# A change to a kernel

A Trainium2 kernel in raw Bass. Each change is traced through the code before it is run; then its result is given, and at the end why.

## The inputs

From the reference program:

~~~python
kernel_name = 'mk_conv_attn_hybrid_d2_conv_nchw512_r2_15d6fb'
~~~

The reference program's inputs, by name, type and shape:

~~~text
x: float32 [4, 256, 32, 32]
L0_conv_Wq: float32 [32, 256]
L0_conv_bq: float32 [32]
L0_conv_Wk: float32 [32, 256]
L0_conv_bk: float32 [32]
L0_conv_Wv: float32 [256, 256]
L0_conv_bv: float32 [256]
L0_conv_alpha: float32 [1]
L1_attn_proxy: float32 [16, 256]
L1_ffn_gate_w: float32 [8, 256]
L1_ffn_w1: float32 [8, 256, 1024]
L1_ffn_b1: float32 [8, 1024]
L1_ffn_w2: float32 [8, 1024, 256]
L1_ffn_b2: float32 [8, 256]
~~~

## The kernel

This version passes the check below. Parts that the changes do not touch are left out, as marked.

~~~python
from contextlib import ExitStack
import concourse.bass as bass
from concourse import mybir
from concourse.alu_op_type import AluOpType as ALU
F32 = mybir.dt.float32
F32R = mybir.dt.float32r
BF16 = mybir.dt.bfloat16
I32 = mybir.dt.int32
U32 = mybir.dt.uint32
ACT = mybir.ActivationFunctionType
AX = mybir.AxisListType
P = 128
B, C, N = 4, 256, 1024
KT = C // P
IT = N // P
NT = B * IT
TOK = B * N
MID = 32
HALF = 512
NP = 16
E, F = 8, 1024
EXT = NP + E
CW = C + EXT
VW = CW + EXT
XW = C + E
REST = IT // 2
FT = F // P
CAP = TOK
PAIR = 2 * P
PAIRS = 2 * TOK // PAIR + E - 1
USUAL = 2 * TOK // PAIR + E // 2
COLS = (E * CAP + E * PAIR) // P
CELLS = E * CAP // P
PAD = PAIR
WROW = 2 * KT * F + 2 * FT * C
W2AT = 2 * KT * F
LN_EPS = 1e-5
CREDIT = 2
def done(i):
    return i + (CREDIT + 1)
def wait_apart(eng, sem, value):
    eng.wait_ge(sem, value)
    eng.nop(nofuse=True)
# ... lines 44 to 52 left out
class Tokens:
# ... lines 54 to 70 left out
    def products(self, pool, fixed, lo, hi, n):
# ... lines 72 to 75 left out
        def wide(x, w):
            return x.unsqueeze(2).to_broadcast([P, m, w])
        def each(x, w):
            return x.unsqueeze(1).to_broadcast([P, m, w])
        pool.wait_ge(self.mv_d, n + 1)
        pool.tensor_tensor(shift, self.mv[:, lo:hi, 0], fixed.minus_one[:, :].to_broadcast([P, m]), ALU.mult)
        pool.tensor_tensor(inv, self.mv[:, lo:hi, 1], fixed.eps[:, :].to_broadcast([P, m]), ALU.add).then_inc(self.inv_step, 1)
        pool.wait_ge(self.inv_step, n * 6 + 1)
        pool.tensor_tensor(inv, inv, fixed.minus_half[:, :].to_broadcast([P, m]), ALU.pow).then_inc(self.inv_step, 1)
        pool.wait_ge(self.inv_step, n * 6 + 2)
        pool.tensor_tensor(shift, shift, inv, ALU.mult).then_inc(self.inv_step, 1)
        pool.tensor_tensor(prods, prods, wide(inv, NP), ALU.mult)
        pool.wait_ge(self.inv_step, n * 6 + 3)
        pool.tensor_tensor(spare, each(self.sums[:, 0:NP], NP), wide(shift, NP), ALU.mult).then_inc(self.inv_step, 1)
        pool.tensor_tensor(gated, each(self.sums[:, NP:EXT], E), wide(shift, E), ALU.mult)
        pool.wait_ge(self.inv_step, n * 6 + 4)
        pool.tensor_tensor(prods, prods, spare, ALU.add).then_inc(self.prods_d, 1)
        pool.wait_ge(self.prods_d, n + 1)
        pool.tensor_tensor(spare[:, :, 0:E], gates, wide(inv, E), ALU.mult).then_inc(self.inv_step, 1)
        pool.wait_ge(self.inv_step, n * 6 + 5)
        pool.tensor_tensor(gated, gated, spare[:, :, 0:E], ALU.add).then_inc(self.inv_step, 1)
    def softmax_in(self, dve, lo, hi, n):
        m = hi - lo
# ... lines 99 to 109 left out
    def softmax_out(self, dve, lo, hi, n):
        m = hi - lo
        weights, total = self.weights[:, lo:hi, :], self.total[:, 0:m]
        dve.wait_ge(self.exp_d, n + 1)
        dve.tensor_reduce(total, weights, AX.X, ALU.add).then_inc(self.total_d, 1)
        dve.wait_ge(self.total_d, n * 2 + 1)
        dve.reciprocal(total, total).then_inc(self.total_d, 1)
        dve.wait_ge(self.total_d, n * 2 + 2)
        dve.tensor_tensor(weights, weights, total.unsqueeze(2).to_broadcast([P, m, NP]), ALU.mult).then_inc(self.weights_d, 1)
BATCHES = ((0, NT - IT), (NT - IT, NT - REST), (NT - REST, NT))
def chunk_of(x, c):
    return x.rearrange("p (b c) d -> p b c d", b=B)[:, :, bass.ds(c, 1), :].rearrange("p b a d -> p b (a d)")
def chunk_tiles(tok, c):
    return chunk_of(tok.t[:, :, :], c)[:, :, 0:C]
def build(nc, x_ch, x_tok, wqk3, bqk3, wv_t, wv, bv, bv_t, alpha, proxy_t, gate_t, w1, b1_t, w2, b2, out):
    wsplit = nc.dram_tensor("wsplit", [E, P, WROW], F32, kind="Internal").ap()
    normed = nc.dram_tensor("normed", [TOK + PAD, XW], F32, kind="Internal").ap()
    with ExitStack() as outer:
        def sem(name):
            return outer.enter_context(nc.semaphore(name))
        def keep(name, shape, dt=F32):
            return outer.enter_context(nc.sbuf_tensor(name, shape, dt))
# ... lines 132 to 145 left out
def stage_a(nc, sem, tok, wbuf, ident, fixed, xraw, wsplit, normed, proxy_t, gate_t,
            x_ch, x_tok, wqk3, bqk3, wv_t, wv, bv, bv_t, alpha, w1, w2):
    with ExitStack() as ctx:
        def sb(name, shape, dt=F32):
            return ctx.enter_context(nc.sbuf_tensor(name, shape, dt))
# ... lines 151 to 174 left out
        ps_sc = ctx.enter_context(nc.psum_tensor("ps_sc", [P, N], F32))
        ps_pt = [ctx.enter_context(nc.psum_tensor(f"ps_pt{i}", [P, N], F32)) for i in range(2)]
        ps_o = ctx.enter_context(nc.psum_tensor("ps_o", [P, 2, HALF], F32))
# ... lines 178 to 197 left out
        def _(sp):
            sp.dma_start(wv_nat, wv.rearrange("(k p) m -> p k m", p=P)).then_inc(ext_in, 16)
            sp.dma_start(wv_raw[:, :, CW:CW + NP], proxy_t.rearrange("(k p) n -> p k n", p=P)).then_inc(ext_in, 16)
            sp.dma_start(wv_raw[:, :, CW + NP:VW], gate_t.rearrange("(k p) n -> p k n", p=P)).then_inc(ext_in, 16)
            sp.dma_start(bv_col, bv_t).then_inc(ext_in, 16)
            for kind in range(2):
                sp.dma_start(wq_raw[:, kind], wqk3[kind].rearrange("(k p) m -> p k m", p=P)).then_inc(wqk_in, 16)
            sp.dma_start(bqk[:, :], bqk3).then_inc(consts, 16)
            sp.dma_start(wv_raw[:, :, 0:C], wv_t.rearrange("(k p) m -> p k m", p=P)).then_inc(consts, 16)
            sp.dma_start(bvb[:, 0, 0:C], bv.partition_broadcast(P)).then_inc(consts, 16)
            sp.dma_start(alb[:, :], alpha.partition_broadcast(P)).then_inc(consts, 16)
            sp.wait_ge(x_in, 16)
            sp.wait_ge(consts, 64)
            sp.dma_start(tok.t[:, :, 0:C], x_tok.rearrange("(g p) c -> p g c", p=P)).then_inc(tok_in, 16)
            def load(e, part):
                src = (w1, w2)[part][bass.ds(e, 1)].rearrange("a (k p) f -> p (a k) f", p=P)
                dst = wraw[:, part].rearrange("p (k f) -> p k f", k=(KT, FT)[part])
                sp.dma_start(dst, src).then_inc(w_in[part], 16)
            def store(i, par, part):
                at = slice(part * W2AT, (part + 1) * W2AT)
                sp.dma_start(wsplit[bass.ds(i + 2, 1)].rearrange("a p w -> (a p) w")[:, at],
                             wbuf[:, par, at].bitcast(F32)).then_inc(w_out[par][part], 16)
            def store_first_layer(e):
                sp.dma_start(wsplit[e, :, 0:W2AT], wbuf[:, e, 0:W2AT].bitcast(F32)).then_inc(w_out[e][0], 16)
            load(2, 0)
            sp.wait_ge(wsm_ok, 2)
            sp.wait_ge(padding_out, 16)
            load(2, 1)
            with sp.Fori(0, E // 2 - 1) as h:
                for par in range(2):
                    for part in range(2):
                        wait_apart(sp, w_lo, done((h * 2 + par) * 2 + part))
                        load((h * 2 + (par + 3)) % E, part)
                        store(h * 2 + par, par, part)
            for part in range(2):
                wait_apart(sp, w_lo, done((E - 2) * 2 + part))
                load(1, part)
                if part == 0:
                    store_first_layer(0)
            wait_apart(sp, w_lo, done((E - 1) * 2))
            store_first_layer(1)
            for par in range(2):
                sp.wait_ge(w_out[par][0], 16 * (E // 2 + 1))
                sp.wait_ge(w_out[par][1], 16 * (E // 2))
        @block.gpsimd
        def _(pool):
            pool.sem_inc(w_lo, CREDIT)
            pool.sem_inc(v_ok, CREDIT)
            for s in w_out[0] + w_out[1]:
                pool.sem_inc(s, 16)
            pool.memset(ones, 1.0).then_inc(ones_ok, 1)
            pool.memset(ident[:, :], 0.0).then_inc(ident0, 1)
            pool.wait_ge(ident0, 1)
            pool.affine_select(out=ident[:, :], in_=ident[:, :], compare_op=ALU.not_equal, fill=1.0,
                               base=0, pattern=[[-1, P]], channel_multiplier=1).then_inc(ident_ok, 1)
            pool.memset(zero_row, 0.0).then_inc(zero_ok, 1)
            pool.memset(fixed.minus_half[:, :], -0.5).then_inc(norm_set, 1)
            pool.memset(fixed.minus_one[:, :], -1.0).then_inc(norm_set, 1)
            pool.memset(fixed.eps[:, :], LN_EPS).then_inc(norm_set, 1)
            pool.wait_ge(zero_ok, 1)
            pool.dma_start(normed[TOK:TOK + PAD, :].rearrange("(h p) c -> p h c", p=P), zero_row).then_inc(padding_out, 16)
            pool.wait_ge(norm_set, 3)
            def image(b, more):
                mine = tok.t[:, bass.ds(b * IT, IT), C:CW]
                for ch in range(4):
                    js = slice(2 * ch, 2 * ch + 2)
                    pool.wait_ge(v_hi, done(b * 4 + ch))
                    pool.tensor_copy(mine[:, js, :], vf[:, ch % 2, :, CW:VW])
                    pool.tensor_tensor(vl[:, js, :], vf[:, ch % 2, :, 0:CW], vh[:, js, :].bitcast(F32),
                                       ALU.subtract).then_inc(v_ok, 1)
                for par in range(2):
                    for part in range(2):
                        if more and (par, part) == (0, 1):
                            pool.wait_ge(x_hi, b + 3)
                            pool.tensor_tensor(xl[:, :, :], xraw[:, :, :], xh[:, :, :].bitcast(F32),
                                               ALU.subtract).then_inc(x_split, 1)
                        pool.wait_ge(w_hi, (b * 4 + (par * 2 + part + 1)) * 2)
                        at, n = part * W2AT, W2AT // 2
                        pool.tensor_tensor(wbuf[:, par, at + n:at + 2 * n], wraw[:, part],
                                           wbuf[:, par, at:at + n].bitcast(F32), ALU.subtract).then_inc(w_lo, 1)
                        if not more and par == 0:
                            tok.products(pool, fixed, *BATCHES[part], part)
            images(pool, image)
            pool.wait_ge(padding_out, 16)
# ... lines 282 to 358 left out
        def _(dve):
# ... lines 360 to 389 left out
            def image(b, more):
                def full_v(ch):
# ... lines 392 to 394 left out
                    dve.tensor_tensor(vf[:, ch % 2], src[:, :, 0:VW], bvb[:, :, :].to_broadcast([P, 2, VW]),
                                      ALU.add).then_inc(v_full, 1)
                def max_tile(it):
                    dve.wait_ge(scored, done(b * IT + it))
# ... lines 399 to 426 left out
                for it in range(IT):
# ... lines 428 to 437 left out
                    dve.wait_ge(recip, done(g))
                    dve.tensor_tensor(scale[:, col], scale[:, col], alb[:, :], ALU.mult).then_inc(scaled, 1)
                    dve.wait_ge(scaled, done(g))
                    if it == 0:
# ... lines 442 to 444 left out
                    dve.wait_ge(summed, done(g))
                    mine = tok.t[:, bass.ds(g, 1), :].rearrange("p a c -> p (a c)")
                    dve.scalar_tensor_tensor(out=mine, in0=ps_o[:, h, 0:CW], scalar=scale[:, col], in1=mine,
                                             op0=ALU.mult, op1=ALU.add).then_inc(added, 1)
                    if more and it == IT - 2:
                        stack(b + 1, 0)
# ... lines 451 to 551 left out
def stage_b(nc, sem, tok, wbuf, wsplit, ident, fixed, xn, tabs, bias1, bias2, records, normed, b1_t, b2, out):
    with ExitStack() as ctx:
        def sb(name, shape, dt=F32):
            return ctx.enter_context(nc.sbuf_tensor(name, shape, dt))
        def ps(name, shape):
            return ctx.enter_context(nc.psum_tensor(name, shape, F32))
        KB = 2 * B
        STRIDE = P + 2 * NP
        causal, before, ones = sb("causal", [P, P]), sb("before", [P, P], BF16), sb("ones", [P, P], BF16)
        expert_id, place0, tile_id = sb("expert_id", [P, E]), sb("place0", [P, E]), sb("tile_id", [P, PAIRS])
        lane_id, column_id = sb("lane_id", [P, P], BF16), sb("column_id", [P, CELLS], BF16)
        part_id, tile_no = sb("part_id", [P, 1]), sb("tile_no", [P, B])
        padding_id, nothing = sb("padding_id", [P, CELLS]), sb("nothing", [P, 2 * CELLS], BF16)
        prod_in, weight_in = sb("prod_in", [P, B, 2 * NP]), sb("weight_in", [P, B, 2 * NP])
# ... lines 566 to 574 left out
        top, top_id = sb("top", [P, B, 8]), sb("top_id", [P, B, 8], U32)
        top_f = sb("top_f", [P, B, 2])
        hot = sb("hot", [P, 2, 2, B, E])
        chose = sb("chose", [P, 2, B, E], BF16)
        counts_m = sb("counts_m", [P, E], BF16)
        newly = sb("newly", [P, 2, E])
        rank = sb("rank", [P, B, E])
        hot_rank = sb("hot_rank", [P, 2, B, E])
        place_f, place_i = sb("place_f", [P, KB]), sb("place_i", [P, KB], I32)
        spot_i, spot = sb("spot_i", [P, 2, KB], I32), sb("spot", [P, 2, KB])
        gap, gap_exp, gap_den = sb("gap", [P, B]), sb("gap_exp", [P, B]), sb("gap_den", [P, B])
        share, hot_share = sb("share", [P, 2, B]), sb("hot_share", [P, 2, B, E])
        lane_tile = sb("lane_tile", [P, 2, KB, P], BF16)
        lane_part, cell = sb("lane_part", [P, 2, KB, P], BF16), sb("cell", [P, 2, KB, CELLS], BF16)
        empty, number = sb("empty", [P, CELLS]), sb("number", [P, CELLS])
        count_i, tiles_i = sb("count_i", [P, E], I32), sb("tiles_i", [P, E], I32)
        n_tiles, ends = sb("n_tiles", [P, E]), sb("ends", [P, E])
        past, picked = sb("past", [P, PAIRS, E]), sb("picked", [P, PAIRS, E])
        passed, starts, first = sb("passed", [P, PAIRS]), sb("starts", [P, PAIRS]), sb("first", [P, PAIRS])
        expert, expert_i = sb("expert", [P, PAIRS]), sb("expert_i", [P, PAIRS], I32)
        ps_out = ps("ps_out", [P, B, HALF])
        ps_a, ps_state = ps("ps_a", [P, HALF]), ps("ps_state", [P, HALF])
        ps_turn, ps_rec = ps("ps_turn", [P, HALF]), ps("ps_rec", [P, 2 * CELLS])
        ps_rank = ps_turn[:, 2 * P:2 * P + B * E]
        ps_count = ps_a[:, 0:E]
        def sems(names):
            return [sem("b_" + n) for n in names.split()]
        const0, routing_set, zeroed, second_in, biases_in = sems("const0 routing_set zeroed second_in biases_in")
        prep_d, turn_mm, turned_d, x1_d = sems("prepared turn_mm turned x_normed")
        a_mm, state_mm, out_mm, rank_mm, rec_mm = sems("a_mm state_mm out_mm rank_mm rec_mm")
        attn_d, state_d, tok_d, stat2_d, mv2_d, raw_d, mg_d = sems("attn state tok stats2 mean_var2 raw_logit mean_gate")
        logit_d, top_d, gap_d, topid_d, topf_d, hot_d, chose_d, rank_d = sems(
            "logit top gap top_id top_f hot chose rank")
        var2_d, inv2_d, shift2_d, gap2_d, gexp_d, den_d, w1_d, w2_d, hs_d, combined = sems(
            "var2 inv_std2 shift2 gap2 gap_exp gap_den share1 share2 hot_share combined")
        newly_d, count_d, hotrank_d, placef_d, placei_d, spoti_d, spot_d = sems(
            "newly count hot_rank place_f place_i spot_i spot")
        lane_d, tile_d, cell_d = sems("lane tile_no cell")
        x2_d, tok_out = sems("x2 tok_out")
        x2_out = sems("x2_out0 x2_out1")
        counted, table_step, decode_step = sems("counted table_step decode_step")
        CH = IT
        def exists(c):
            return not isinstance(c, int) or 0 <= c < CH
        def middle_and_end(eng, body):
            with eng.Fori(0, CH // 2 - 2) as k:
                for j in range(2):
                    body(k * 2 + (2 + j), j)
            for i in range(CH - 2, CH + 2):
                body(i, i % 2)
        block = ctx.enter_context(nc.Block())
        out_v = out[0:TOK, :].rearrange("(b c p) d -> c p b d", b=B, p=P)
        normed_v = normed[0:TOK, :].rearrange("(b c p) d -> c p b d", b=B, p=P)
        @block.sync
        def _(sp):
            sp.dma_start(wbuf[:, 1, 0:W2AT].bitcast(F32), wsplit[0, :, 0:W2AT]).then_inc(second_in, 16)
            sp.dma_start(bias1[:, :, :], b1_t).then_inc(biases_in, 16)
            sp.dma_start(bias2[:, :, :].rearrange("p e c -> p (e c)"),
                         b2.rearrange("e c -> (e c)").partition_broadcast(P)).then_inc(biases_in, 16)
            def body(i, par):
                if exists(i - 1):
                    wait_apart(sp, combined, done(i - 1))
                    wait_apart(sp, x2_d, done(i - 1))
                    sp.dma_start(normed_v[bass.ds(i - 1, 1)].rearrange("a p b d -> p (a b) d"), x2[:, 1 - par]).then_inc(x2_out[1 - par], 16)
                if exists(i):
                    wait_apart(sp, tok_d, done(i))
                    sp.dma_start(out_v[bass.ds(i, 1)].rearrange("a p b d -> p (a b) d"),
                                 chunk_tiles(tok, i)).then_inc(tok_out, 16)
            for i in range(0, 2):
                body(i, i % 2)
            middle_and_end(sp, body)
            sp.wait_ge(tok_out, 16 * CH)
            for s in x2_out:
                sp.wait_ge(s, 8 * CH)
            sp.wait_ge(biases_in, 32)
            sp.wait_ge(second_in, 16)
        @block.gpsimd
        def _(pool):
            for s in (prep_d, var2_d, inv2_d, shift2_d, gap2_d, w2_d, hs_d, combined, newly_d, count_d, lane_d, tile_d):
                pool.sem_inc(s, CREDIT)
            def prepare(c, par):
                pool.wait_ge(turn_mm, done(c - 1))
                pool.wait_ge(state_mm, done(c - 2))
                pool.wait_ge(out_mm, done(c - 2))
                pool.wait_ge(x1_d, done(c - 2))
                if isinstance(c, int):
                    pool.wait_ge(tok.weights_d, 2 if c < REST else 3)
                else:
                    pool.wait_ge(tok.weights_d, 3)
                prods = chunk_of(tok.t[:, :, :], c)[:, :, C:C + NP]
                pool.tensor_copy(prod_in[:, :, 0:NP], prods)
                pool.tensor_copy(weight_in[:, :, 0:NP], chunk_of(tok.weights[:, :, :], c))
                pool.tensor_copy(prod[:, par].rearrange("p (b n) -> p b n", b=B)[:, :, 0:NP], prods)
                pool.tensor_copy(xn[:, par, :, C:XW], chunk_of(tok.gated[:, :, :], c))
                pool.tensor_copy(inv_shift[:, par], tok.inv_shift[:, :, :].rearrange("p s (b c) -> p s b c", b=B)[
                    :, :, :, bass.ds(c, 1)].rearrange("p s b a -> p s (b a)")).then_inc(prep_d, 1)
            def relative_gap(c):
                pool.wait_ge(gap_d, done(c))
                pool.wait_ge(inv2_d, done(c))
                pool.tensor_tensor(gap[:, :], gap[:, :], inv2[:, :], ALU.mult).then_inc(gap2_d, 1)
            def count(c, par):
                pool.wait_ge(chose_d, done(c))
                pool.tensor_tensor(newly[:, :, :], chose[:, par, 0:2], chose[:, par, 2:4], ALU.add).then_inc(newly_d, 1)
                pool.wait_ge(newly_d, done(c * 2))
                pool.tensor_tensor(newly[:, 0, :], newly[:, 0, :], newly[:, 1, :], ALU.add).then_inc(newly_d, 1)
                pool.wait_ge(newly_d, done(c * 2 + 1))
                pool.wait_ge(rank_mm, done(c))
                pool.tensor_tensor(counts_m[:, :], counts_m[:, :], newly[:, 0, :], ALU.add).then_inc(count_d, 1)
            def combine(c, par):
                pool.wait_ge(w1_d, done(c))
                pool.tensor_tensor(share[:, 1, :], gap_exp[:, :], share[:, 0, :], ALU.mult).then_inc(w2_d, 1)
                pool.wait_ge(w2_d, done(c))
                pool.tensor_tensor(hot_share[:, :, :, :], hot[:, par], share[:, :, :].unsqueeze(3).to_broadcast([P, 2, B, E]),
                                   ALU.mult).then_inc(hs_d, 1)
                pool.wait_ge(hs_d, done(c))
                if exists(c - 2):
                    pool.wait_ge(x2_out[par], (c - par) * 8)
                pool.tensor_tensor(x2[:, par, :, C:XW], hot_share[:, 0], hot_share[:, 1], ALU.add).then_inc(combined, 1)
            def mark_lanes(c, par):
                wait_apart(pool, spot_d, done(c))
                wait_apart(pool, rec_mm, done(c - 2))
                lanes = lane_id[:, :]
                for k in range(2):
                    for b in range(B):
                        mine = spot[:, 0, k * B + b:k * B + b + 1]
                        pool.tensor_scalar(lane_tile[:, par, k * B + b, :], lanes, mine, tile_no[:, b:b + 1],
                                           ALU.is_equal, ALU.mult)
                        last = pool.tensor_scalar(lane_part[:, par, k * B + b, :], lanes, mine, part_id[:, 0:1],
                                                  ALU.is_equal, ALU.mult)
                last.then_inc(lane_d, 1)
                wait_apart(pool, lane_d, done(c))
                pool.tensor_scalar(tile_no[:, :], tile_no[:, :], 1.0, None, ALU.add).then_inc(tile_d, 1)
                pool.wait_ge(tile_d, done(c))
            def normalise(c):
                pool.wait_ge(mv2_d, done(c))
                pool.wait_ge(x2_d, done(c - 1))
                pool.tensor_tensor(shift2[:, :], mv2[:, :, 0], fixed.minus_one[:, :].to_broadcast([P, B]), ALU.mult)
                pool.tensor_tensor(inv2[:, :], mv2[:, :, 1], fixed.eps[:, :].to_broadcast([P, B]), ALU.add).then_inc(var2_d, 1)
                pool.wait_ge(var2_d, done(c))
                pool.tensor_tensor(inv2[:, :], inv2[:, :], fixed.minus_half[:, :].to_broadcast([P, B]), ALU.pow).then_inc(inv2_d, 1)
                pool.wait_ge(inv2_d, done(c))
                pool.tensor_tensor(shift2[:, :], shift2[:, :], inv2[:, :], ALU.mult).then_inc(shift2_d, 1)
            def body(i, par):
                if exists(i - 1):
                    relative_gap(i - 1)
                if exists(i + 2):
                    prepare(i + 2, par)
                if exists(i - 1):
                    combine(i - 1, 1 - par)
                    count(i - 1, 1 - par)
                    mark_lanes(i - 1, 1 - par)
                if exists(i):
                    normalise(i)
            pool.memset(prod_in[:, :, :], 0.0)
            pool.memset(weight_in[:, :, :], 0.0).then_inc(const0, 1)
            pool.wait_ge(const0, 1)
            pool.wait_ge(zeroed, 1)
            body(-2, 0)
            pool.memset(causal[:, :], 1.0).then_inc(const0, 1)
            pool.memset(before[:, :], 1.0).then_inc(const0, 1)
            pool.memset(ones[:, :], 1.0)
            pool.wait_ge(const0, 3)
            pool.affine_select(out=causal[:, :], in_=causal[:, :], compare_op=ALU.is_ge, fill=0.0, base=0,
                               pattern=[[1, P]], channel_multiplier=-1).then_inc(routing_set, 1)
            pool.affine_select(out=before[:, :], in_=before[:, :], compare_op=ALU.is_gt, fill=0.0, base=0,
                               pattern=[[1, P]], channel_multiplier=-1)
            for dst, pattern, base, channel in (
                    (expert_id[:, :], [[1, E]], 0, 0), (place0[:, :], [[CAP, E]], 0, 0), (tile_id[:, :], [[1, PAIRS]], 0, 0),
                    (lane_id[:, :], [[1, P]], 0, 0), (column_id[:, :], [[1, CELLS]], 0, 0), (part_id[:, :], [[0, 1]], 0, 1),
                    (tile_no[:, :], [[IT, B]], 1, 0),
                    (padding_id[:, :], [[0, CELLS // 2], [P, 2]], TOK + P, 1)):
                pool.iota(dst, pattern=pattern, base=base, channel_multiplier=channel, allow_small_or_imprecise_dtypes=True)
            pool.iota(records[:, CELLS:COLS], pattern=[[0, (COLS - CELLS) // 2], [P, 2]], base=TOK, channel_multiplier=1
                      ).then_inc(routing_set, 1)
            pool.wait_ge(routing_set, 2)
            tok.products(pool, fixed, *BATCHES[2], 2)
            for i in range(-1, 2):
                body(i, i % 2)
            middle_and_end(pool, body)
        @block.scalar
        def _(act):
            for s in (turned_d, x1_d, gexp_d, x2_d):
                act.sem_inc(s, CREDIT)
            def apply(dst, tiles, inv_std, shift):
                for b in range(B):
                    last = act.activation(dst[:, b, 0:C], tiles[:, b, :], ACT.Identity, bias=shift[:, b:b + 1],
                                          scale=inv_std[:, b:b + 1])
                return last
            def first_norm(c, par):
                act.wait_ge(prep_d, done(c))
                act.wait_ge(out_mm, done(c - 2))
                act.wait_ge(state_mm, done(c - 2))
                apply(xn[:, par], chunk_tiles(tok, c), inv_shift[:, par, 0], inv_shift[:, par, 1]).then_inc(x1_d, 1)
            def second_norm(c, par):
                act.wait_ge(shift2_d, done(c))
                act.wait_ge(tok_d, done(c))
                if exists(c - 2):
                    act.wait_ge(x2_out[par], (c - par) * 8)
                apply(x2[:, par], chunk_tiles(tok, c), inv2, shift2).then_inc(x2_d, 1)
            def evacuate_turned(c, par):
                act.wait_ge(turn_mm, done(c))
                act.wait_ge(out_mm, done(c - 2))
                act.activation(prod_t[:, par], ps_turn[:, 0:P], ACT.Copy)
                for b in range(B):
                    rows = slice(b * 2 * NP, b * 2 * NP + NP)
                    last = act.activation(weight_t[rows, par, b, :], ps_turn[rows, P:2 * P], ACT.Copy)
                last.then_inc(turned_d, 1)
            def body(i, par):
                if exists(i - 1):
                    act.wait_ge(gap2_d, done(i - 1))
                    act.activation(gap_exp[:, :], gap[:, :], ACT.Exp).then_inc(gexp_d, 1)
                if exists(i + 2):
                    first_norm(i + 2, par)
                if exists(i - 1):
                    second_norm(i - 1, 1 - par)
                if exists(i + 2):
                    evacuate_turned(i + 2, par)
            act.wait_ge(zeroed, 2)
            body(-2, 0)
            body(-1, 1)
            tok.exponential(act, *BATCHES[2], 2)
            for i in range(0, 2):
                body(i, i % 2)
            middle_and_end(act, body)
        @block.vector
        def _(dve):
            for s in (attn_d, state_d, tok_d, stat2_d, mv2_d, raw_d, mg_d, logit_d, top_d, gap_d, topid_d, topf_d,
                      hot_d, chose_d, rank_d, den_d, w1_d, hotrank_d, placef_d, placei_d, spoti_d,
                      spot_d, cell_d):
                dve.sem_inc(s, CREDIT)
            def mask(c):
                dve.wait_ge(a_mm, done(c))
                dve.tensor_tensor(attn[:, :, :], ps_a[:, :].rearrange("p (b t) -> p b t", b=B),
                                  causal[:, :].unsqueeze(1).to_broadcast([P, B, P]), ALU.mult).then_inc(attn_d, 1)
            def grow_state(c, par):
                dve.wait_ge(state_mm, done(c))
                dve.wait_ge(out_mm, done(c - 1))
                dve.wait_ge(state_d, done(c - 1))
                dve.tensor_tensor(state[:, 1 - par], ps_state[:, 0:XW], state[:, par], ALU.add).then_inc(state_d, 1)
            def add_out(c):
                dve.wait_ge(out_mm, done(c))
                dve.tensor_tensor(raw_logit[:, :, :], ps_out[:, :, C:XW], chunk_of(tok.t[:, :, :], c)[:, :, C + NP:CW],
                                  ALU.add).then_inc(raw_d, 1)
                dve.tensor_tensor(chunk_tiles(tok, c), ps_out[:, :, 0:C], chunk_tiles(tok, c), ALU.add).then_inc(tok_d, 1)
            def read_rank(c):
                dve.wait_ge(rank_mm, done(c))
                dve.tensor_tensor(rank[:, :, :], ps_rank.rearrange("p (b e) -> p b e", b=B),
                                  place0[:, :].unsqueeze(1).to_broadcast([P, B, E]), ALU.add).then_inc(rank_d, 1)
            def statistics(c):
                dve.wait_ge(shift2_d, done(c - 1))
                wait_apart(dve, tok_d, done(c))
                for b in range(B):
                    last = dve.bn_stats(stat2[:, b, :], chunk_tiles(tok, c)[:, b, :])
                last.then_inc(stat2_d, 1)
            def mean_var(c):
                wait_apart(dve, stat2_d, done(c))
                for b in range(B):
                    last = dve.bn_aggr(mv2[:, b, :], stat2[:, b, :])
                last.then_inc(mv2_d, 1)
            def logits(c):
                dve.wait_ge(mv2_d, done(c))
                dve.tensor_tensor(mean_gate[:, :, :], tok.sums[:, NP:EXT].unsqueeze(1).to_broadcast([P, B, E]),
                                  mv2[:, :, 0:1].to_broadcast([P, B, E]), ALU.mult).then_inc(mg_d, 1)
                dve.wait_ge(mg_d, done(c))
                dve.tensor_tensor(logit[:, :, :], raw_logit[:, :, :], mean_gate[:, :, :], ALU.subtract).then_inc(logit_d, 1)
            def first_share(c):
                dve.wait_ge(gexp_d, done(c))
                dve.wait_ge(combined, done(c - 1))
                dve.tensor_scalar(gap_den[:, :], gap_exp[:, :], 1.0, None, ALU.add).then_inc(den_d, 1)
                dve.wait_ge(den_d, done(c))
                dve.reciprocal(share[:, 0, :], gap_den[:, :]).then_inc(w1_d, 1)
            def choose(c):
                wait_apart(dve, logit_d, done(c))
                for b in range(B):
                    last = dve.max(top[:, b, :], logit[:, b, :])
                last.then_inc(top_d, 1)
                dve.wait_ge(top_d, done(c))
                dve.wait_ge(gexp_d, done(c - 1))
                dve.tensor_tensor(gap[:, :], top[:, :, 1], top[:, :, 0], ALU.subtract).then_inc(gap_d, 1)
                for b in range(B):
                    last = dve.max_index(top_id[:, b, :], top[:, b, :], logit[:, b, :])
                last.then_inc(topid_d, 1)
            def rank_chosen(c, par):
                dve.wait_ge(rank_d, done(c))
                dve.tensor_tensor(hot_rank[:, :, :, :], hot[:, par], rank[:, :, :].unsqueeze(1).to_broadcast([P, 2, B, E]),
                                  ALU.mult).then_inc(hotrank_d, 1)
            def find_places(c):
                dve.wait_ge(hotrank_d, done(c))
                dve.tensor_reduce(place_f[:, :], hot_rank[:, :, :, :].rearrange("p k b e -> p (k b) e"), AX.X, ALU.add
                                  ).then_inc(placef_d, 1)
            def whole_places(c):
                dve.wait_ge(placef_d, done(c))
                dve.tensor_copy(place_i[:, :], place_f[:, :]).then_inc(placei_d, 1)
            def find_spots(c):
                dve.wait_ge(placei_d, done(c))
                dve.tensor_scalar(spot_i[:, 0, :], place_i[:, :], P - 1, None, ALU.bitwise_and)
                dve.tensor_scalar(spot_i[:, 1, :], place_i[:, :], P.bit_length() - 1, None, ALU.arith_shift_right
                                  ).then_inc(spoti_d, 1)
            def real_spots(c):
                dve.wait_ge(spoti_d, done(c))
                dve.wait_ge(lane_d, done(c - 1))
                dve.tensor_copy(spot[:, :, :], spot_i[:, :, :]).then_inc(spot_d, 1)
            def mark_cells(c, par):
                dve.wait_ge(spot_d, done(c))
                dve.wait_ge(rec_mm, done(c - 2))
                for kb in range(KB):
                    last = dve.tensor_scalar(cell[:, par, kb, :], column_id[:, :], spot[:, 1, kb:kb + 1], None, ALU.is_equal)
                last.then_inc(cell_d, 1)
            def mark(c, par):
                dve.wait_ge(topid_d, done(c))
                dve.tensor_copy(top_f[:, :, :], top_id[:, :, 0:2]).then_inc(topf_d, 1)
                dve.wait_ge(topf_d, done(c))
                for k in range(2):
                    last = dve.tensor_tensor(hot[:, par, k], expert_id[:, :].unsqueeze(1).to_broadcast([P, B, E]),
                                             top_f[:, :, k:k + 1].to_broadcast([P, B, E]), ALU.is_equal)
                last.then_inc(hot_d, 1)
                dve.wait_ge(hot_d, done(c))
                dve.tensor_tensor(chose[:, par], hot[:, par, 0], hot[:, par, 1], ALU.add).then_inc(chose_d, 1)
            def body(i, par):
                if exists(i):
                    add_out(i)
                if exists(i - 1):
                    read_rank(i - 1)
                if exists(i):
                    statistics(i)
                if exists(i - 1):
                    rank_chosen(i - 1, 1 - par)
                if exists(i + 1):
                    mask(i + 1)
                if exists(i - 1):
                    find_places(i - 1)
                if exists(i):
                    mean_var(i)
                if exists(i - 1):
                    whole_places(i - 1)
                if exists(i):
                    logits(i)
                if exists(i - 1):
                    find_spots(i - 1)
                    first_share(i - 1)
                if exists(i + 1):
                    grow_state(i + 1, 1 - par)
                if exists(i - 1):
                    real_spots(i - 1)
                if exists(i):
                    choose(i)
                    mark(i, par)
                if exists(i - 1):
                    mark_cells(i - 1, 1 - par)
            def make_table():
                n = 0
                def then(instruction):
                    nonlocal n
                    n += 1
                    instruction.then_inc(table_step, 1)
                    dve.wait_ge(table_step, n)
                def per_pair(x):
                    return x.unsqueeze(1).to_broadcast([P, PAIRS, E])
                dve.wait_ge(counted, 1)
                then(dve.tensor_scalar(count_i[:, :], ps_count, float(PAIR - 1), None, ALU.add))
                then(dve.tensor_scalar(tiles_i[:, :], count_i[:, :], PAIR.bit_length() - 1, None, ALU.arith_shift_right))
                then(dve.tensor_scalar(n_tiles[:, :], tiles_i[:, :], 1.0, None, ALU.max))
                then(dve.tensor_tensor_scan(ends[:, :], ones[:, 0:E], n_tiles[:, :], 0.0, ALU.mult, ALU.add))
                dve.tensor_copy(tabs[:, T_TOTAL, 0:1], ends[:, E - 1:E])
                then(dve.tensor_tensor(past[:, :, :], tile_id[:, :].unsqueeze(2).to_broadcast([P, PAIRS, E]),
                                       per_pair(ends[:, :]), ALU.is_ge))
                then(dve.tensor_reduce(passed[:, :], past[:, :, :], AX.X, ALU.add))
                then(dve.tensor_tensor(picked[:, :, :], past[:, :, :], per_pair(n_tiles[:, :]), ALU.mult))
                then(dve.tensor_reduce(starts[:, :], picked[:, :, :], AX.X, ALU.add))
                then(dve.tensor_tensor(starts[:, :], tile_id[:, :], starts[:, :], ALU.subtract))
                then(dve.tensor_scalar(starts[:, :], starts[:, :], float(PAIR // P), None, ALU.mult))
                then(dve.scalar_tensor_tensor(out=tabs[:, T_COLUMN, :], in0=passed[:, :], scalar=float(CAP // P),
                                              in1=starts[:, :], op0=ALU.mult, op1=ALU.add))
                then(dve.tensor_scalar(expert[:, :], passed[:, :], float(E - 1), None, ALU.min))
                dve.tensor_copy(tabs[:, T_EXPERT, :], expert[:, :])
                dve.tensor_scalar(tabs[:, T_NEXT, :], expert[:, :], 1.0, float(E - 1), ALU.add, ALU.min)
                dve.memset(tabs[:, T_FIRST, 0:1], 0)
                dve.tensor_tensor(first[:, 1:PAIRS], expert[:, 1:PAIRS], expert[:, 0:PAIRS - 1], ALU.is_gt)
                dve.memset(tabs[:, T_CHANGED, 0:1], 0)
                dve.tensor_scalar(tabs[:, T_CHANGED, 1:2], expert[:, 1:2], 0.0, None, ALU.is_gt)
                dve.tensor_tensor(tabs[:, T_CHANGED, 2:PAIRS], expert[:, 2:PAIRS], expert[:, 0:PAIRS - 2], ALU.is_gt)
                then(dve.tensor_copy(expert_i[:, :], expert[:, :]))
                dve.tensor_scalar(tabs[:, T_BUFFER, :], expert_i[:, :], 1, None, ALU.bitwise_and)
                then(dve.scalar_tensor_tensor(out=tabs[:, T_FIRST, 1:PAIRS], in0=expert[:, 1:PAIRS], scalar=float(E - 1),
                                              in1=first[:, 1:PAIRS], op0=ALU.is_lt, op1=ALU.mult))
            def decode():
                def then(instruction, n):
                    instruction.then_inc(decode_step, 1)
                    dve.wait_ge(decode_step, n)
                dve.wait_ge(rec_mm, done(CH - 1))
                then(dve.tensor_copy(number[:, :], ps_rec[:, CELLS:2 * CELLS]), 1)
                dve.scalar_tensor_tensor(out=empty[:, :], in0=ps_rec[:, 0:CELLS], scalar=0.0, in1=padding_id[:, :],
                                         op0=ALU.is_equal, op1=ALU.mult)
                then(dve.scalar_tensor_tensor(out=number[:, :], in0=ps_rec[:, 0:CELLS], scalar=float(P), in1=number[:, :],
                                              op0=ALU.mult, op1=ALU.add), 2)
                then(dve.scalar_tensor_tensor(out=records[:, 0:CELLS], in0=number[:, :], scalar=float(P), in1=empty[:, :],
                                              op0=ALU.subtract, op1=ALU.add), 3)
            dve.memset(prod[:, :, :], 0.0)
            dve.memset(weight_t[:, :, :, :], 0.0).then_inc(zeroed, 1)
# ... lines 974 to 987 left out
        def _(pe):
            for s in (turn_mm, a_mm, state_mm, out_mm, rank_mm, rec_mm):
                pe.sem_inc(s, CREDIT)
            def turn(c):
                pe.wait_ge(prep_d, done(c))
                pe.wait_ge(turned_d, done(c - 1))
                if exists(c - 3):
# ... lines 995 to 1017 left out
            def rank_choices(c, par):
                pe.wait_ge(chose_d, done(c))
                pe.wait_ge(count_d, done(c - 1))
                if exists(c + 2):
                    pe.wait_ge(turned_d, done(c + 2))
                mine = chose[:, par]
                pe.matmul(ps_rank, before[:, :], mine.rearrange("p b e -> p (b e)"), start=True, stop=False)
                for d in range(1, B):
                    pe.matmul(ps_rank[:, d * E:B * E], ones[:, :], mine[:, 0:B - d, :].rearrange("p b e -> p (b e)"),
                              start=False, stop=False)
                for b in range(B):
                    last = pe.matmul(ps_rank[:, b * E:(b + 1) * E], ones[:, :], counts_m[:, :], start=False, stop=b == B - 1)
                last.then_inc(rank_mm, 1)
            def record(c, par):
                pe.wait_ge(lane_d, done(c))
                pe.wait_ge(cell_d, done(c))
                for kb in range(KB):
                    end = isinstance(c, int) and c == CH - 1 and kb == KB - 1
                    pe.matmul(ps_rec[:, 0:CELLS], lane_tile[:, par, kb, :], cell[:, par, kb, :], start=False, stop=False)
                    last = pe.matmul(ps_rec[:, CELLS:2 * CELLS], lane_part[:, par, kb, :], cell[:, par, kb, :],
                                     start=False, stop=end)
                last.then_inc(rec_mm, 1)
            def body(i, par):
                if exists(i):
# ... lines 1042 to 1056 left out
            middle_and_end(pe, body)
            pe.wait_ge(count_d, done(CH - 1))
            pe.wait_ge(attn_d, done(CH - 1))
            pe.matmul(ps_count, ones[:, :], counts_m[:, :], start=True, stop=True).then_inc(counted, 1)
T_EXPERT, T_COLUMN, T_FIRST, T_NEXT, T_BUFFER, T_TOTAL, T_CHANGED = range(7)
def stage_c(nc, sem, wbuf, ident, tabs, bias1, bias2, records, wsplit, normed, out):
    with ExitStack() as ctx:
        def sb(name, shape, dt=F32):
            return ctx.enter_context(nc.sbuf_tensor(name, shape, dt))
        def ps(name, shape):
            return ctx.enter_context(nc.psum_tensor(name, shape, F32))
        SLOT, LEAD = 4, 3
        BANKS = FT // 2
# ... lines 1070 to 1086 left out
        def banks(u, q):
            return u * BANKS + (q + 1 + CREDIT * BANKS)
        def halves(u, s):
            return u * 2 + (s + 1 + CREDIT * 2)
# ... lines 1091 to 1119 left out
        def _(sp):
            def first_layer(u, slot):
                changed, e = entry(sp, T_CHANGED, u, 1), entry(sp, T_EXPERT, u, E - 1)
                if later(u, 2):
                    wait_apart(sp, h_mm, banks(u - 2, BANKS - 1))
                sp.dma_start(wbuf[:, slot % 2, 0:W2AT].bitcast(F32),
                             wsplit[bass.ds(e, 1)].rearrange("a p w -> (a p) w")[:, 0:W2AT],
                             cond=changed).then_inc(w1_in[slot % 2], 16)
            def second_layer(t):
                first, nxt = entry(sp, T_FIRST, t, 1), entry(sp, T_NEXT, t, E - 1)
                buffer = entry(sp, T_BUFFER, t, 1)
                wait_apart(sp, y_mm, done(t - 1))
                if later(t, 1):
                    wait_apart(sp, w2_in, t * 16)
                sp.dma_start(wbuf[:, bass.ds(1 - buffer, 1), W2AT:WROW].rearrange("p a w -> p (a w)").bitcast(F32),
                             wsplit[bass.ds(nxt, 1)].rearrange("a p w -> (a p) w")[:, W2AT:WROW],
                             cond=first).then_inc(w2_in, 16)
            def run(lo, hi):
                def body(u, slot):
                    if within(u + 2, max(lo, 1), hi):
                        first_layer(u + 2, (slot + 2) % SLOT)
                    if within(u, max(lo - 1, 0), hi - 1):
                        second_layer(u)
                for u in range(max(lo, 1), lo + 2):
                    first_layer(u, u % SLOT)
                if lo:
                    second_layer(lo - 1)
                steps(sp, body, lo, hi, hi)
                for par in range(2):
                    sp.wait_ge(w1_in[par], 16 * ((hi - 1 + par) // 2))
                sp.wait_ge(w2_in, (hi - 1) * 16)
            all_pairs(sp, run)
        @block.gpsimd
        def _(pool):
            for s in (from_d, to_d):
                pool.sem_inc(s, CREDIT)
            def gather(u, slot):
                column = entry(pool, T_COLUMN, u, COLS - 2)
                if later(u, SLOT):
                    wait_apart(pool, x_in[slot], before(u, slot) * 32)
                pool.tensor_copy(from_row[:, slot, :], records[:, bass.ds(column, 2)]).then_inc(from_d, 1)
                if later(u, SLOT):
                    wait_apart(pool, xt_mm, done(u - SLOT))
                    wait_apart(pool, share_d, done(u - SLOT))
                wait_apart(pool, from_d, done(u))
                for s in range(2):
                    pool.indirect_dma_start(out=x[:, slot, s, :], out_offset=None, in_=normed,
                                            in_offset=bass.IndirectOffsetOnAxis(ap=from_row[:, slot, s:s + 1], axis=0)
                                            ).then_inc(x_in[slot], 16)
            def scatter(u, par):
                column = entry(pool, T_COLUMN, u, COLS - 2)
                if later(u, 1):
                    wait_apart(pool, y_out, u * 32)
                pool.tensor_copy(to_row[:, par, :], records[:, bass.ds(column, 2)]).then_inc(to_d, 1)
                wait_apart(pool, y_d, done(u))
                wait_apart(pool, to_d, done(u))
                for s in range(2):
                    pool.indirect_dma_start(out=out, out_offset=bass.IndirectOffsetOnAxis(ap=to_row[:, par, s:s + 1], axis=0),
                                            in_=y[:, par, s, :], in_offset=None, compute_op=ALU.add).then_inc(y_out, 16)
            def run(lo, hi):
                def body(u, slot):
                    if within(u + LEAD, lo, hi):
                        gather(u + LEAD, (slot + LEAD) % SLOT)
                    if within(u - 2, lo, hi):
                        scatter(u - 2, slot % 2)
                for u in range(lo, min(lo + LEAD, hi)):
                    gather(u, u % SLOT)
                steps(pool, body, lo, hi, hi + 1)
                pool.wait_ge(y_out, hi * 32)
            all_pairs(pool, run)
        @block.scalar
        def _(act):
            act.sem_inc(xh_d, CREDIT)
            act.sem_inc(g_d, CREDIT * BANKS)
            def x_high(u, par):
                act.wait_ge(xt_mm, done(u))
                act.wait_ge(h_mm, banks(u - 2, BANKS - 1))
                act.activation(xth[:, par], ps_x[:, :, :], ACT.Copy).then_inc(xh_d, 1)
            def hidden(u):
                e = entry(act, T_EXPERT, u, E - 1)
                for q in range(BANKS):
                    act.wait_ge(h_mm, banks(u, q))
                    if q % 2 == 0:
                        act.wait_ge(gl_d, halves(u - 1, q // 2))
                    for f in (2 * q, 2 * q + 1):
                        last = act.activation(g[:, f, :], ps_h[:, q, f % 2, :], ACT.Gelu_apprx_tanh,
                                              bias=bias1[:, bass.ds(e, 1), f:f + 1].rearrange("p a f -> p (a f)"))
                    last.then_inc(g_d, 1)
            def run(lo, hi):
                def body(u, slot):
                    if within(u, lo, hi):
                        hidden(u)
                    if within(u + 1, lo, hi):
                        x_high(u + 1, 1 - slot % 2)
                x_high(lo, lo % 2)
                steps(act, body, lo, hi, hi - 1)
            all_pairs(act, run)
        @block.vector
        def _(dve):
            for s in (xl_d, yb_d, y_d, share_d):
                dve.sem_inc(s, CREDIT)
            for s in (gh_d, gl_d):
                dve.sem_inc(s, CREDIT * 2)
            def x_low(u, slot):
                par = slot % 2
                dve.wait_ge(xh_d, done(u))
                dve.tensor_tensor(xtl[:, par], ps_x[:, :, :], xth[:, par].bitcast(F32), ALU.subtract).then_inc(xl_d, 1)
            def keep_share(u, slot):
                e = entry(dve, T_EXPERT, u, E - 1)
                dve.wait_ge(x_in[slot], (before(u, slot) + 1) * 32)
                dve.tensor_copy(share[:, slot, :], x[:, slot, :, bass.ds(C + e, 1)].rearrange("p s a -> p (s a)")).then_inc(share_d, 1)
            def split_hidden(u, par, s):
                at = slice(s * FT // 2, (s + 1) * FT // 2)
                dve.wait_ge(g_d, banks(u, 2 * s + 1))
                dve.wait_ge(y_mm, done(u - 2))
                dve.tensor_copy(gh[:, par, at], g[:, at, :]).then_inc(gh_d, 1)
                dve.wait_ge(gh_d, halves(u, s))
                dve.tensor_tensor(gl[:, par, at], g[:, at, :], gh[:, par, at].bitcast(F32), ALU.subtract).then_inc(gl_d, 1)
            def result(u, slot):
                e, par = entry(dve, T_EXPERT, u, E - 1), slot % 2
                dve.wait_ge(y_mm, done(u))
                dve.wait_ge(y_d, done(u - 1))
                dve.tensor_tensor(yb[:, :, :], ps_y[par][:, :, :], bias2[:, bass.ds(e, 1), :].to_broadcast([P, 2, C]),
                                  ALU.add).then_inc(yb_d, 1)
                if later(u, 2):
                    dve.wait_ge(y_out, (u - 1) * 32)
                dve.wait_ge(yb_d, done(u))
                dve.wait_ge(share_d, done(u))
                for s in range(2):
                    last = dve.tensor_scalar(y[:, par, s, :], yb[:, s, :], share[:, slot, s:s + 1], None, ALU.mult)
                last.then_inc(y_d, 1)
            def run(lo, hi):
                def body(u, slot):
                    par = slot % 2
                    if within(u - 2, lo, hi):
                        result(u - 2, (slot + 2) % SLOT)
                    if within(u, lo, hi):
                        split_hidden(u, par, 0)
                    if within(u + 1, lo, hi):
                        x_low(u + 1, (slot + 1) % SLOT)
                        keep_share(u + 1, (slot + 1) % SLOT)
                    if within(u, lo, hi):
                        split_hidden(u, par, 1)
                x_low(lo, lo % SLOT)
                keep_share(lo, lo % SLOT)
                steps(dve, body, lo, hi, hi + 1)
            all_pairs(dve, run)
# ... lines 1267 to 1318 left out
INPUTS = ["x_ch", "x_tok", "wqk3", "bqk3", "wv_t", "wv", "bv", "bv_t", "alpha", "proxy_t", "gate_t", "w1", "b1_t", "w2", "b2"]
def kernel(x, L0_conv_Wq, L0_conv_bq, L0_conv_Wk, L0_conv_bk, L0_conv_Wv, L0_conv_bv, L0_conv_alpha,
# ... lines 1321 to 1326 left out
    laid = {
        "x_ch": flat,
        "x_tok": flat.transpose(0, 2, 1).reshape(TOK, C),
        "wqk3": np.stack([np.tile(wq.T, (1, 3)), np.tile(wk.T, (1, 3))]),
        "bqk3": np.stack([np.tile(np.asarray(L0_conv_bq), 3), np.tile(np.asarray(L0_conv_bk), 3)], axis=1),
# ... lines 1332 to 1345 left out
    for name in INPUTS:
        a = np.ascontiguousarray(laid[name])
        arrays[f"in_{name}"] = a
        args.append(nc.dram_tensor(f"in_{name}", a.shape, mybir.dt.from_np(a.dtype), kind="ExternalInput").ap())
    out = nc.dram_tensor("out_tok", (TOK + PAD, C), F32, kind="ExternalOutput").ap()
# ... lines 1351 to 1354 left out
~~~

## The check

Each version is built for the chip and then run in the instruction-level simulator with its race detector on. The run must end, and the outputs must be finite and agree with the reference within bounds. A version can fail by a data race, a semaphore race, a deadlock, NaN or inf, wrong values, a read of memory that it has not written, or a refusal by the build. The simulator fills memory that was never written with NaN and refuses most reads of bytes that still belong to an earlier tile.

## Change 1, to the kernel above

~~~diff
--- before.py
+++ after.py
@@ -650,7 +650,7 @@
             sp.wait_ge(second_in, 16)
         @block.gpsimd
         def _(pool):
-            for s in (prep_d, var2_d, inv2_d, shift2_d, gap2_d, w2_d, hs_d, combined, newly_d, count_d, lane_d, tile_d):
+            for s in (prep_d, var2_d, inv2_d, shift2_d, gap2_d, w2_d, hs_d, combined, newly_d, count_d, tile_d):
                 pool.sem_inc(s, CREDIT)
             def prepare(c, par):
                 pool.wait_ge(turn_mm, done(c - 1))
@@ -690,21 +690,9 @@
                 if exists(c - 2):
                     pool.wait_ge(x2_out[par], (c - par) * 8)
                 pool.tensor_tensor(x2[:, par, :, C:XW], hot_share[:, 0], hot_share[:, 1], ALU.add).then_inc(combined, 1)
-            def mark_lanes(c, par):
-                wait_apart(pool, spot_d, done(c))
-                wait_apart(pool, rec_mm, done(c - 2))
-                lanes = lane_id[:, :]
-                for k in range(2):
-                    for b in range(B):
-                        mine = spot[:, 0, k * B + b:k * B + b + 1]
-                        pool.tensor_scalar(lane_tile[:, par, k * B + b, :], lanes, mine, tile_no[:, b:b + 1],
-                                           ALU.is_equal, ALU.mult)
-                        last = pool.tensor_scalar(lane_part[:, par, k * B + b, :], lanes, mine, part_id[:, 0:1],
-                                                  ALU.is_equal, ALU.mult)
-                last.then_inc(lane_d, 1)
+            def next_tile(c):
                 wait_apart(pool, lane_d, done(c))
                 pool.tensor_scalar(tile_no[:, :], tile_no[:, :], 1.0, None, ALU.add).then_inc(tile_d, 1)
-                pool.wait_ge(tile_d, done(c))
             def normalise(c):
                 pool.wait_ge(mv2_d, done(c))
                 pool.wait_ge(x2_d, done(c - 1))
@@ -722,9 +710,10 @@
                 if exists(i - 1):
                     combine(i - 1, 1 - par)
                     count(i - 1, 1 - par)
-                    mark_lanes(i - 1, 1 - par)
                 if exists(i):
                     normalise(i)
+                if exists(i - 1):
+                    next_tile(i - 1)
             pool.memset(prod_in[:, :, :], 0.0)
             pool.memset(weight_in[:, :, :], 0.0).then_inc(const0, 1)
             pool.wait_ge(const0, 1)
@@ -800,7 +789,7 @@
         def _(dve):
             for s in (attn_d, state_d, tok_d, stat2_d, mv2_d, raw_d, mg_d, logit_d, top_d, gap_d, topid_d, topf_d,
                       hot_d, chose_d, rank_d, den_d, w1_d, hotrank_d, placef_d, placei_d, spoti_d,
-                      spot_d, cell_d):
+                      spot_d, cell_d, lane_d):
                 dve.sem_inc(s, CREDIT)
             def mask(c):
                 dve.wait_ge(a_mm, done(c))
@@ -872,7 +861,6 @@
                                   ).then_inc(spoti_d, 1)
             def real_spots(c):
                 dve.wait_ge(spoti_d, done(c))
-                dve.wait_ge(lane_d, done(c - 1))
                 dve.tensor_copy(spot[:, :, :], spot_i[:, :, :]).then_inc(spot_d, 1)
             def mark_cells(c, par):
                 dve.wait_ge(spot_d, done(c))
@@ -880,6 +868,15 @@
                 for kb in range(KB):
                     last = dve.tensor_scalar(cell[:, par, kb, :], column_id[:, :], spot[:, 1, kb:kb + 1], None, ALU.is_equal)
                 last.then_inc(cell_d, 1)
+                wait_apart(dve, tile_d, done(c - 1))
+                for k in range(2):
+                    for b in range(B):
+                        mine = spot[:, 0, k * B + b:k * B + b + 1]
+                        dve.tensor_scalar(lane_tile[:, par, k * B + b, :], lane_id[:, :], mine, tile_no[:, b:b + 1],
+                                          ALU.is_equal, ALU.mult)
+                        last = dve.tensor_scalar(lane_part[:, par, k * B + b, :], lane_id[:, :], mine, part_id[:, 0:1],
+                                                 ALU.is_equal, ALU.mult)
+                last.then_inc(lane_d, 1)
             def mark(c, par):
                 dve.wait_ge(topid_d, done(c))
                 dve.tensor_copy(top_f[:, :, :], top_id[:, :, 0:2]).then_inc(topf_d, 1)
~~~

### Trace

1. Hunks in order.
- Pool's credit list loses `lane_d`.
- `mark_lanes` becomes `next_tile`. It keeps the `lane_d` wait and the `tile_no` update, and drops the 16 `tensor_scalar` per chunk, the waits on `spot_d` and `rec_mm`, and the self-wait on `tile_d`.
- In Pool's `body`, `next_tile(i - 1)` now runs after `normalise(i)`.
- The DVE credit list gains `lane_d`.
- `real_spots` loses `dve.wait_ge(lane_d, done(c - 1))`.
- `mark_cells` gains a `tile_d` wait and the 16 writes of `lane_tile`/`lane_part`, with `last.then_inc(lane_d, 1)`.

2. Semaphore counts, with `done(i)` = i+3 and CREDIT 2. `lane_d` starts at 2 from the DVE and then takes one increment per chunk, so it is c+3 after chunk c. Pool waits for c+3 in `next_tile(c)`, and PE waits for c+3 in `record`. `tile_d` starts at 2 from Pool and is c+3 after `next_tile(c)`.
The DVE waits `done(c - 1)`, which is c+2:
- c=0: 2, the credit alone, with `tile_no` still at its iota base 1.
- c=1: 3, after `next_tile(0)`.
- c=4: 6, after `next_tile(3)`.
- c=7: 9, after `next_tile(6)`.
Could `tile_d` run ahead, so that chunk c reads c+2? `next_tile(c)` waits for `lane_d` c+3, which the last DVE marking of chunk c posts. The two strictly alternate. Each semaphore has increments from one engine only, the credit included.

3. First reads of Pool's constants by the DVE. `lane_id`, `part_id` and `tile_no` are iotas placed before the `records` iota that posts `routing_set`. The DVE's own start-up waits are left out. Is there a printed chain? `mark_cells(0)` runs in DVE body(1), after `first_share(0)` waits `gexp_d`. ACT posts that after `gap2_d` for chunk 0. Pool posts `gap2_d` in its body(1), after `pool.wait_ge(routing_set, 2)`. That is the same completion on which Pool's own old reads rested. The chain orders the three tensors.

4. `spot`. The DVE writes it in `real_spots(c)` and posts `spot_d`. `mark_cells` begins with `dve.wait_ge(spot_d, done(c))`, and this covers `spot[:, 0]` as well as `spot[:, 1]`. The removed `lane_d` wait had protected `spot` from being overwritten under Pool's reads. Pool no longer reads it. The remaining case is `real_spots(c)` overwriting `spot` after the DVE's readings for c-1. The part of DVE body(c + 1) ahead of `real_spots(c)` lies between them. In it `wait_apart(dve, tok_d, done(c + 1))` and `wait_apart(dve, stat2_d, ...)` wait for later instructions of the same strict FIFO queue, so the earlier readings are over.

5. `lane_tile[:, par]` and `lane_part[:, par]` reuse. The previous reader is PE's `record(c - 2)`. The wait `dve.wait_ge(rec_mm, done(c - 2))` stands in `mark_cells` before both the cell and the lane writes. For c=2 it asks 3, after `record(0)`; for c=7 it asks 8, after `record(5)`. PE then waits on `lane_d` before it reads. Closed.

6. `tile_no` on Pool. The self-wait `pool.wait_ge(tile_d, done(c))` is gone. Is `next_tile(c + 1)` reading a value not yet written? It waits for `lane_d` at c+4, posted by DVE work that first waited `tile_d` at c+3, the completion of `next_tile(c)`. The round trip through the DVE orders them.

7. What else did the removed `lane_d` wait carry for the DVE? It proved that Pool had passed `combine(c - 1)` and `count(c - 1)`.
- `mark(i)` overwrites `chose[:, par]`, last read by Pool's `count(i - 2)`. In DVE body(i), `read_rank(i - 1)` waits `rank_mm` for i-1. PE's `rank_choices(i - 1)` waits `count_d` `done(c - 1)`, so `count(i - 2)` is complete. PE's reads of `chose` are covered by the same `rank_mm`.
- `mark(i)` overwrites `hot[:, par]`, last read by `combine(i - 2)`. `first_share(i - 1)` waits `combined` `done(c - 1)`, which is i-2, before `mark(i)`.
- `share[:, 0]` is guarded by that same wait.
- `mv2` is guarded by `shift2_d` in `statistics`.
- `gap` is guarded by `gexp_d` in `choose`.
None of these needs `lane_d`.

8. What did the removed Pool waits carry for Pool itself?
- `newly` is read by the third add of `count(c)` and rewritten by `count(c + 1)`. Between them lie `normalise(c + 1)` with its self-waits on `var2_d` and `inv2_d`. Each core also keeps its own partitions in order, and no operand crosses partitions.
- `counts_m` in `count(c + 1)` follows `rank_mm` for c+1, which follows `count_d` for c.
- `hot_share` in `combine(c + 1)` follows `w1_d`, which the DVE posts after `combined` for c.
- `inv2` is read by `relative_gap(i - 1)` and rewritten in `normalise(i)`. Its `x2_d` wait at i-1 comes from ACT after ACT waited `gap2_d` for i-1.
All are ordered.

9. Is there a cycle? DVE body(i) ends with `mark_cells(i - 1)`, waiting on `next_tile(i - 2)` at the end of Pool body(i-1). That one waits on `mark_cells(i - 2)` at the end of DVE body(i-1), one body back. Pool body(i) cannot start before that DVE body ends. Does DVE body(i-1) need Pool body(i)? Pool's `relative_gap(i - 1)` already needed `gap_d` from `choose(i - 1)` in that same DVE body. What follows it there is `mark(i - 1)` with DVE self-waits, then `mark_cells(i - 2)` with `rec_mm` for i-4 and `tile_d` for i-3. The old Pool body(i-1) itself waited `rec_mm` for i-4 before reaching body(i), so the unseen order in PE's `body` gains no new demand here. `shift2_d` for i-1, needed by DVE body(i), comes from `normalise(i - 1)`, now placed ahead of `next_tile(i - 2)`. No cycle.

10. Ends of the loop. Chunks 0 to 7: `middle_and_end` runs 2 to 5 in the Fori and then 6 to 9. At i=8 `exists(7)` holds, so the DVE marks chunk 7 and Pool runs `next_tile(7)`. At i=9 nothing runs on either. PE's `record(7)` finds `lane_d` at 10.

11. Operands. `tensor_scalar` on VectorE takes bf16 `lane_id`, bf16 output and two `[P, 1]` fp32 scalars. The Trainium skill's Vector engine page asks that two pointer scalars share a dtype, and `spot`, `tile_no` and `part_id` are all `F32`. Everything is in SBUF and starts at partition 0, so no quadrant rule is touched. Values are at most 32 for tiles and 127 for partitions, exact in bf16. The arithmetic is unchanged. The two-port mode only makes Pool or the DVE, whichever issues second, block for a time. No memory is added.

12. Weighing. No fault was found. The riskiest new access is the DVE reading `tile_no` while Pool updates it, closed by `wait_apart(dve, tile_d, done(c - 1))` on one side and `wait_apart(pool, lane_d, done(c))` on the other. The riskiest removed order is the reuse of `chose`, closed by `rank_mm` behind `count_d`. The hidden part of PE's `body` leaves a small remainder. The forecast is a pass.

Verdict before the run: it passes the check (chance of passing: 92 in 100).

### Result

The version passed the check. It also gave the right result on a Trainium2 chip.

## Why change 1 passed

A near version failed with a data race:

~~~text
RaceCondition: Single-core race (core 0)
WRITE(tile_no) without proper synchronization with prior op READ(tile_no) which is DVE instruction #370, but this WRITE is only synchronized with DVE instructions through #352.
Prior Instruction I-2870 : DVE TensorScalarPtr out=[dt.bfloat16@lane_tile_set+512:[[2048, 128], [1, 128]]] in=[dt.bfloat16@lane_id_set:[[128, 128], [1, 128]], dt.float32@spot_set+4:[[16, 128], [1, 1]], dt.float32@tile_no_set:[[4, 128], [1, 1]]] op0=AluOpType.is_equal reverse0=False op1=AluOpType.mult reverse1=False apply_transpose=False is_tensor_scalar_addr=False is_scalar_tensor_tensor=False is_tensor_tensor_scan=False negate_second_output=False 
[cut]
~~~

From that version to this one:

~~~diff
--- before.py
+++ after.py
@@ -651,5 +651,5 @@
         @block.gpsimd
         def _(pool):
-            for s in (prep_d, var2_d, inv2_d, shift2_d, gap2_d, w2_d, hs_d, combined, newly_d, count_d):
+            for s in (prep_d, var2_d, inv2_d, shift2_d, gap2_d, w2_d, hs_d, combined, newly_d, count_d, tile_d):
                 pool.sem_inc(s, CREDIT)
             def prepare(c, par):
@@ -691,4 +691,7 @@
                     pool.wait_ge(x2_out[par], (c - par) * 8)
                 pool.tensor_tensor(x2[:, par, :, C:XW], hot_share[:, 0], hot_share[:, 1], ALU.add).then_inc(combined, 1)
+            def next_tile(c):
+                wait_apart(pool, lane_d, done(c))
+                pool.tensor_scalar(tile_no[:, :], tile_no[:, :], 1.0, None, ALU.add).then_inc(tile_d, 1)
             def normalise(c):
                 pool.wait_ge(mv2_d, done(c))
@@ -710,4 +713,6 @@
                 if exists(i):
                     normalise(i)
+                if exists(i - 1):
+                    next_tile(i - 1)
             pool.memset(prod_in[:, :, :], 0.0)
             pool.memset(weight_in[:, :, :], 0.0).then_inc(const0, 1)
@@ -785,5 +790,5 @@
             for s in (attn_d, state_d, tok_d, stat2_d, mv2_d, raw_d, mg_d, logit_d, top_d, gap_d, topid_d, topf_d,
                       hot_d, chose_d, rank_d, den_d, w1_d, hotrank_d, placef_d, placei_d, spoti_d,
-                      spot_d, cell_d, lane_d, tile_d):
+                      spot_d, cell_d, lane_d):
                 dve.sem_inc(s, CREDIT)
             def mask(c):
@@ -873,5 +878,4 @@
                                                  ALU.is_equal, ALU.mult)
                 last.then_inc(lane_d, 1)
-                dve.tensor_scalar(tile_no[:, :], tile_no[:, :], 1.0, None, ALU.add).then_inc(tile_d, 1)
             def mark(c, par):
                 dve.wait_ge(topid_d, done(c))
~~~

The most breakable place is the rewrite of `tile_no`, whose old values the DVE's marking reads. In this version Pool updates it only after `wait_apart(pool, lane_d, done(c))`. `lane_d` is posted by the last of the 16 `tensor_scalar`, so all eight reads of `tile_no` in that chunk are over. In the other direction, `wait_apart(dve, tile_d, done(c - 1))` holds chunk c's reads until the update after chunk c-1. The credits give c+3 on `lane_d` and c+2 on `tile_d`.

The near version had the DVE add 1 to `tile_no` directly after `last.then_inc(lane_d, 1)`, with no wait between. Its message reports a WRITE(tile_no) against the READ in DVE instruction #370, while the write was synchronised only through #352. The operands `lane_tile_set+512` and `spot_set+4` fit par 0, k=1, b=0 if offsets count elements. The writer is not printed, but is likely that added `tensor_scalar`.

The rule comes from the message: being later on the DVE's queue did not count as order for a write after a read. The Trainium skill's PSUM page calls that queue strict FIFO, and its Vector engine page says the DRAIN does not make a read after a write safe. The latter gives no such measurement for a write after a read, so harm from the near version on a chip is not run. The passing version's own result on the chip was right.

The trace in hindsight. The forecast was right. Steps 2 and 12 decided it: `lane_d` and `tile_d` alternate strictly, and they close the pair that the near version's message names. Step 4 is false for the last chunk. It says of the DVE body before `real_spots(c)` overwrites `spot`: "In it `wait_apart(dve, tok_d, done(c + 1))`". `real_spots(7)` runs in body(8), where `exists(8)` is false, so that body has neither `add_out` nor `statistics`. There `dve.wait_ge(spoti_d, done(c))` waits for a later DVE instruction and keeps the order. Step 9 leaned partly on PE's `body`, which is left out; the clean end settles that doubt about deadlock. Step 3 did not see the DVE's start-up, but its chain through `gexp_d` is printed.

To carry over. When work moves to another engine, check each in-place update of an operand it reads: a wait that covers the last reader must stand before the write, or an explicit drain between them if reader and writer share a queue; sharing the DVE queue alone is not enough.
